# A change to a kernel

A Trainium2 kernel in raw Bass. Each change is traced through the code before it is run; then its result is given, and at the end why.

## The inputs

The reference program's inputs, by name, type and shape:

~~~text
L0_attn_x: float32 [8, 256, 128]
L0_attn_Wq: float32 [128, 128]
L0_attn_bq: float32 [128]
L0_attn_Wkd: float32 [128, 64]
L0_attn_bkd: float32 [64]
L0_attn_Wku: float32 [32, 256]
L0_attn_bku: float32 [256]
L0_attn_Wo: float32 [128, 128]
L0_attn_bo: float32 [128]
L0_ffn_shared_w1: float32 [512, 128]
L0_ffn_shared_b1: float32 [512]
L0_ffn_shared_w2: float32 [128, 512]
L0_ffn_shared_b2: float32 [128]
L0_ffn_router_w: float32 [8, 128]
L0_ffn_router_b: float32 [8]
L0_ffn_spec_w1: float32 [8, 512, 128]
L0_ffn_spec_b1: float32 [8, 512]
L0_ffn_spec_w2: float32 [8, 128, 512]
L0_ffn_spec_b2: float32 [8, 128]
L0_c: float32 [8, 128]
L0_wmod: float32 [128, 768]
L1_attn_alpha: float32 [1, 1, 128]
L1_attn_fc_w: float32 [128, 128]
L1_attn_fc_b: float32 [128]
L1_attn_fc_r_w: float32 [128, 128]
L1_attn_fc_r_b: float32 [128]
L1_attn_fc_i_w: float32 [128, 128]
L1_attn_fc_i_b: float32 [128]
L1_attn_fc_gate_w: float32 [128, 128]
L1_attn_fc_gate_b: float32 [128]
L1_attn_norm_w: float32 [128]
L1_attn_norm2_w: float32 [128]
L1_attn_mlp_gate_w: float32 [384, 128]
L1_attn_mlp_gate_b: float32 [384]
L1_attn_mlp_fc_w: float32 [384, 128]
L1_attn_mlp_fc_b: float32 [384]
L1_attn_out_w: float32 [128, 384]
L1_attn_out_b: float32 [128]
L1_ffn_Wg: float32 [128, 8]
L1_ffn_W1: float32 [8, 128, 256]
L1_ffn_W3: float32 [8, 128, 256]
L1_ffn_W2: float32 [8, 256, 128]
L1_c: float32 [8, 128]
L1_wmod: float32 [128, 768]
~~~

## The kernel

This version passes the check below. Parts that the changes do not touch are left out, as marked.

~~~python
import concourse.bass as bass
from concourse import mybir
from contextlib import ExitStack
TOK, D, BATCHES, SEQ = 2048, 128, 8, 256
BLK, NBLK = 512, 4
HEADS, HD, GROUPS = 16, 8, 4
UNITS = BATCHES * GROUPS
E0, F0 = 9, 512
E1, F1 = 8, 256
SCALE = HD ** -0.5
MASKED = -1e30
VECS = dict(bo=1, bq=4, q_sign=1, q_keep=1, k_keep=1, b1=4 * E0, b2=E0, pb=4, gb=3, fb=3,
            outb=1, alpha=1, norm=1, norm2=1, bkd=1, c=16, prio=8,
            w_sign=1, w_keep=1, lat_sign=1, lat_keep=1)
# ... lines 15 to 23 left out
def build(nc, xT, wmod, vecs, mats, kmats, rows, w0, w1, comb0, comb1, outT):
# ... lines 25 to 27 left out
    with ctx:
# ... lines 29 to 32 left out
        def f(ap):
            return ap.bitcast(f32)
        def blk(tile, t, n=BLK):
            return tile[:, t * n:(t + 1) * n]
# ... lines 37 to 43 left out
        RA = sb("RA", [128, 8192], r32)
# ... lines 45 to 66 left out
        PS = ctx.enter_context(nc.psum_tensor("PS", [128, 8, 512], f32))
        def vec(name, i=0):
            return V[:, VAT[name] + i:VAT[name] + i + 1]
# ... lines 70 to 82 left out
        LAT = RA[0:98, 3072:5120]
        KMS = RA[0:98, 5120:5760]
        KMR = RA[0:98, 5760:6400]
        LATR = RA[0:98, 6400:7936].rearrange("p (r n) -> p r n", r=3)
        SUM_BANK, VALUE_BANK = (0, 4, 2, 3), (5, 4, 2, 3)
# ... lines 88 to 113 left out
        in_x = [sem(f"in_x{t}") for t in range(NBLK)]
# ... lines 115 to 124 left out
        (proj_done, qk_evac, qx_ready, s_done, max_done, mp_ready, mt_done, qm_ready, st_done,
         exp_done, pv_done, ot_done, su_done, ls_done, rsx_done, on_done, vx_ready, wo_done) = map(
            sem, ("proj_done", "qk_evac", "qx_ready", "s_done", "max_done", "mp_ready",
                  "mt_done", "qm_ready", "st_done", "exp_done", "pv_done", "ot_done", "su_done",
# ... lines 129 to 135 left out
        kms_done, sel_psum, lr_done, lr_more, l_done = map(
            sem, ("kms_done", "sel_psum", "lr_done", "lr_more", "l_done"))
# ... lines 138 to 157 left out
        projected = [(p, t) for t in range(NBLK) for p in (0, 1, 3)] + [(2, t) for t in range(NBLK)]
# ... lines 159 to 169 left out
        def _(sp):
            sp.dma_start(V[:, :], vecs).then_inc(in_vec, 16)
            for t in range(NBLK):
# ... lines 173 to 205 left out
            for t in range(NBLK):
                sp.wait_ge(x_upd, 4 * 3 + t + 1)
                sp.dma_start(blk(outT, t), blk(X, t)).then_inc(out_done, 16)
            sp.wait_ge(out_done, 16 * NBLK)
        @block.gpsimd
        def _(gp):
# ... lines 212 to 241 left out
            gp.wait_ge(l_done, 1)
            gp.tensor_scalar(LH[:, :], lm, 1.0, 0.0, ALU.mult, ALU.add).then_inc(l1_split, 1)
            def split_weights(n, e, slot, width, staged=WS):
# ... lines 245 to 248 left out
                gp.tensor_tensor(out=WL[:, slot, 0:width], in0=staged[:, 0:width], in1=f(WH[:, slot, 0:width]),
                                 op=ALU.subtract).then_inc(s["split"], 1)
# ... lines 251 to 256 left out
            def experts(n, ne, width):
# ... lines 258 to 277 left out
                for m in range(24, 32):
# ... lines 279 to 281 left out
                    if m >= 28 and ne == 9:
                        gp.wait_ge(l1_split, 1)
                        part = slice((m - 28) * MATS["l1"] // 4, (m - 27) * MATS["l1"] // 4)
                        gp.tensor_tensor(out=LL[:, part], in0=lm[:, part], in1=f(LH[:, part]), op=ALU.subtract)\
                          .then_inc(l1_split, 1)
            def join(n):
# ... lines 288 to 290 left out
                gp.tensor_tensor(out=QKX[:, n % 4, :, :], in0=QKT[:, :, :], in1=f(QKR), op=ALU.subtract)\
# ... lines 292 to 301 left out
            for t in range(NBLK):
# ... lines 303 to 305 left out
            for t in range(NBLK):
# ... lines 307 to 310 left out
            for t in range(NBLK):
                split_hidden(4, XC, t)
            for t in range(NBLK):
# ... lines 314 to 320 left out
            for t in range(NBLK):
                split_hidden(5, HN, t)
        @block.scalar
        def _(act):
# ... lines 325 to 341 left out
            def norm_stats(k, src):
                act.preload_act_table_set("natural_log_exp_and_others")
                for t in range(NBLK):
# ... lines 345 to 347 left out
                inverse(k, NBLK - 1)
# ... lines 349 to 351 left out
            act.activation(SP[:, 0:1], vec("alpha"), ACT.Abs).then_inc(sp_done, 1)
# ... lines 353 to 357 left out
            for t in range(NBLK):
                act.wait_ge(kd_done, t + 1)
                act.activation(LG[0:64, t * BLK:(t + 1) * BLK], PS[0:64, t, :], ACT.Gelu, bias=vec("bkd")[0:64, :])\
                   .then_inc(lat_done, 1)
            def evac_proj(n, g):
# ... lines 363 to 367 left out
                act.activation(QKT[:, 0, :], PS[:, 6, 0:256], ACT.Identity,
                               bias=KEPT[:, g:g + 1], scale=vec("q_keep")).then_inc(qk_evac, 1)
                act.activation(QKR[:, 0, :], PS[:, 6, 0:256], ACT.Identity,
                               bias=SIGNED[:, g:g + 1]).then_inc(qk_evac, 1)
                act.activation(QKT[:, 1, :], PS[:, 6, 256:512], ACT.Copy, scale=vec("k_keep")).then_inc(qk_evac, 1)
# ... lines 373 to 399 left out
            def rounded_latents(t):
                act.wait_ge(sel_psum, t + 1)
                if t == 3:
                    act.wait_ge(l_done, 1)
                act.activation(LATR[:, t % 3, :], PS[0:98, SUM_BANK[t], :], ACT.Copy, scale=vec("lat_sign")[0:98, :])\
                   .then_inc(lr_more, 1)
            act.preload_act_table_set("natural_log_exp_and_others")
            evac_proj(0, 0)
            for t in range(1, NBLK):
# ... lines 409 to 484 left out
            def gates1(which):
                for i, (p, t) in enumerate(projected):
                    if p in which:
                        act.wait_ge(p1_psum, i + 1)
                        func = (ACT.Sigmoid, ACT.Sigmoid, ACT.Gelu)[p]
                        act.activation(blk((R_, I_, GATE)[p], t), PS[:, i % 8, :], func, bias=vec("pb", p))\
# ... lines 491 to 518 left out
            for t in range(1, NBLK):
# ... lines 520 to 523 left out
            for t in range(NBLK):
                for c in range(3):
# ... lines 526 to 529 left out
                    act.activation(GG[:, c, :], PS[:, c, :], ACT.Gelu, bias=vec("gb", c)).then_inc(gg_done, 1)
# ... lines 531 to 578 left out
        def _(dve):
            def centre(k, t):
                dve.wait_ge(mean_done, 4 * centred(k) + t + 1)
                dve.tensor_tensor(out=blk(XC, t), in0=blk(X, t), in1=PS[:, mean_bank(k, t), :], op=ALU.subtract)\
                   .then_inc(cen_done, 1)
            def normalise(k, t):
                layer, which = k // 2 if k < 5 else 1, {0: 0, 1: 1, 2: 0, 5: 1}[k]
                dve.wait_ge(rstd_done, norm_at(k, t) + 1)
                dve.tensor_tensor(out=blk(HN, t), in0=blk(XC, t), in1=blk(STAT, t), op=ALU.mult)\
                   .then_inc(nrm_done, 1)
                dve.wait_ge(nrm_done, norm_at(k, t) + 1)
                for b in (2 * t, 2 * t + 1):
                    dve.tensor_scalar(blk(HN, b, SEQ), blk(HN, b, SEQ), MC[:, layer, which, b:b + 1],
                                      MOD[:, layer, 3 * which, b:b + 1], ALU.mult, ALU.add)\
                       .then_inc(hn_done, 1)
            def rms(k, src, weight, t):
                dve.wait_ge(rstd_done, norm_at(k, t) + 1)
                dve.scalar_tensor_tensor(out=blk(XC, t), in0=blk(src, t), scalar=vec(weight),
                                         in1=blk(STAT, t), op0=ALU.mult, op1=ALU.mult)\
                   .then_inc(nrm_done, 1)
            def rest(k, src, t):
                dve.wait_ge(hh_done, 4 * split_at(k) + t + 1)
                dve.tensor_tensor(out=blk(HL, t), in0=blk(src, t), in1=f(blk(HH, t)), op=ALU.subtract)\
# ... lines 602 to 630 left out
            def route1():
# ... lines 632 to 639 left out
                link(dve.tensor_tensor(out=lg, in0=logits, in1=each(m1), op=ALU.subtract))
# ... lines 641 to 646 left out
                link(dve.tensor_tensor(out=e2, in0=e2, in1=each(m2), op=ALU.subtract))
# ... lines 648 to 650 left out
                dve.wait_ge(s["exps"], 1)
                link(dve.tensor_scalar(den, ODDS[:, :], 0.5, 0.5, ALU.mult, ALU.add))
                link(dve.tensor_tensor(out=e, in0=k2, in1=k1, op=ALU.subtract))
                link(dve.tensor_tensor(out=e, in0=e, in1=each(den), op=ALU.mult))
                dve.tensor_tensor(out=COMB[:, :, 0:8], in0=k1, in1=e, op=ALU.add).then_inc(s["comb"], 1)
            def largest():
                s = moe[0]
                dve.memset(COMB[:, :, 8:9], 1.0).then_inc(s["comb"], 1)
                dve.wait_ge(in_rows, 16)
                dve.wait_ge(s["logits"], 1)
                dve.tensor_tensor(out=lg, in0=logits, in1=ROWS[:, 128:136].unsqueeze(1).to_broadcast([128, 16, 8]),
                                  op=ALU.add).then_inc(s["rstep"], 1)
                dve.wait_ge(s["rstep"], 1)
                dve.tensor_reduce(m1, lg, axis=AX.X, op=ALU.max).then_inc(s["rstep"], 1)
            def first_equal():
                s = moe[0]
                dve.wait_ge(s["rstep"], 2)
                dve.tensor_tensor(out=k1, in0=lg, in1=each(m1), op=ALU.is_equal).then_inc(s["rstep"], 1)
                dve.wait_ge(s["rstep"], 3)
                dve.tensor_tensor(out=k1, in0=k1, in1=prio, op=ALU.mult).then_inc(s["rstep"], 1)
                dve.wait_ge(s["rstep"], 4)
                dve.tensor_reduce(km1, k1, axis=AX.X, op=ALU.max).then_inc(s["rstep"], 1)
            def second_largest():
                s = moe[0]
                dve.wait_ge(s["rstep"], 5)
                dve.tensor_tensor(out=k1, in0=k1, in1=each(km1), op=ALU.is_equal).then_inc(s["rstep"], 1)
                dve.wait_ge(s["rstep"], 6)
                dve.scalar_tensor_tensor(out=e2, in0=k1, scalar=-3e38, in1=lg, op0=ALU.mult, op1=ALU.add)\
                   .then_inc(s["rstep"], 1)
                dve.wait_ge(s["rstep"], 7)
                dve.tensor_reduce(m2, e2, axis=AX.X, op=ALU.max).then_inc(s["rstep"], 1)
                dve.wait_ge(s["rstep"], 8)
                dve.tensor_tensor(out=den, in0=m2, in1=m1, op=ALU.subtract).then_inc(s["odds"], 1)
                dve.tensor_tensor(out=k2, in0=e2, in1=each(m2), op=ALU.is_equal).then_inc(s["rstep"], 1)
            def second_chosen():
                s = moe[0]
                dve.wait_ge(s["rstep"], 9)
                dve.tensor_tensor(out=k2, in0=k2, in1=prio, op=ALU.mult).then_inc(s["rstep"], 1)
                dve.wait_ge(s["rstep"], 10)
                dve.tensor_reduce(km2, k2, axis=AX.X, op=ALU.max).then_inc(s["rstep"], 1)
                dve.wait_ge(s["rstep"], 11)
                dve.tensor_tensor(out=k2, in0=k2, in1=each(km2), op=ALU.is_equal).then_inc(s["rstep"], 1)
            def shares():
                s = moe[0]
                dve.wait_ge(s["rstep"], 12)
                dve.tensor_tensor(out=e, in0=k2, in1=k1, op=ALU.subtract).then_inc(s["rstep"], 1)
                dve.tensor_tensor(out=w, in0=k1, in1=k2, op=ALU.add).then_inc(s["rstep"], 1)
                dve.wait_ge(s["rstep"], 14)
                dve.wait_ge(s["exps"], 1)
                dve.tensor_tensor(out=e, in0=e, in1=each(ODDS[:, :]), op=ALU.mult).then_inc(s["rstep"], 1)
                dve.wait_ge(s["rstep"], 15)
                dve.tensor_tensor(out=w, in0=w, in1=e, op=ALU.add).then_inc(s["rstep"], 1)
                dve.wait_ge(s["rstep"], 16)
                dve.tensor_scalar(COMB[:, :, 0:8], w, 0.5, None, ALU.mult).then_inc(s["comb"], 1)
            def moe_scale(s, m, m0):
                bias = V[:, VAT["b2"] + m // 4:VAT["b2"] + m // 4 + 1]
                pair = m // 8
                slot = m0 // 4 % 2
                dve.wait_ge(s["y"], m + 1)
                dve.wait_ge(s[f"wb_in{slot}"], 16 * (pair + 1))
                if m0 >= 2:
                    dve.wait_ge(s["acc"], m - 1)
                t = m0 % 4
                dve.scalar_tensor_tensor(out=YW[:, m0 % 2, :], in0=PS[:, 4 + m0 % 4, :], scalar=bias,
                                         in1=WB[:, slot, t * BLK:(t + 1) * BLK], op0=ALU.add, op1=ALU.mult)\
                   .then_inc(s["ymul"], 1)
            dve.memset(LG[64:65, :], 1.0).then_inc(latent_one, 1)
            dve.wait_ge(in_vec, 16)
            for t in range(NBLK):
                centre(0, t)
            bias = V[:, VAT["bq"]:VAT["bq"] + 4]
            dve.tensor_scalar(KEPT[:, :], bias, vec("q_keep"), None, ALU.mult).then_inc(qk_bias, 1)
            dve.tensor_scalar(SIGNED[:, :], bias, vec("q_sign"), -1.0, ALU.mult, ALU.mult).then_inc(qk_bias, 1)
            dve.wait_ge(flipped, 2)
            dve.tensor_scalar(KMR[:, 0:640], KM[:, 0:640], vec("w_sign")[0:98, :], None, ALU.mult).then_inc(kms_done, 1)
            dve.wait_ge(kms_done, 1)
            dve.scalar_tensor_tensor(out=KMS[:, 0:640], in0=KM[:, 0:640], scalar=vec("w_keep")[0:98, :], in1=f(KMR[:, 0:640]),
                                     op0=ALU.mult, op1=ALU.subtract).then_inc(kms_done, 1)
            dve.wait_ge(mod_psum, 1)
            mp = PS[:, 7, 0:96].rearrange("p (l i b) -> p l i b", l=2, i=6)
            dve.tensor_copy(MOD[:, :, :, :], mp).then_inc(mod_done, 1)
            dve.tensor_scalar(MC[:, :, :, :], mp[:, :, 1::3, :], 1.0, None, ALU.add).then_inc(mod_done, 1)
            dve.wait_ge(mod_done, 2)
            gates = MOD[:, :, 2::3, :]
            dve.tensor_scalar(GS[:, :, :, :], gates, 0.0, 2.0, ALU.is_ge, ALU.mult).then_inc(gate_done, 1)
            for layer in range(2):
                dve.scalar_tensor_tensor(out=GA[:, layer, :, :], in0=gates[:, layer, :, :], scalar=-1.0,
                                         in1=gates[:, layer, :, :], op0=ALU.mult, op1=ALU.max)\
                   .then_inc(gate_done, 1)
            dve.wait_ge(gate_done, 3)
            dve.tensor_scalar(GA[:, :, :, :], GA[:, :, :, :], 0.25, None, ALU.max).then_inc(gate_done, 1)
            dve.wait_ge(gate_done, 4)
            dve.scalar_tensor_tensor(out=MG[:, :, :, :].rearrange("p l w b -> p (l w b)"),
                                     in0=GS[:, :, :, :].rearrange("p l w b -> p (l w b)"), scalar=-1.0,
                                     in1=GA[:, :, :, :].rearrange("p l w b -> p (l w b)"),
                                     op0=ALU.add, op1=ALU.mult).then_inc(gate_done, 1)
            for t in range(NBLK):
                normalise(0, t)
            def latents(t):
                if t == 0:
                    dve.wait_ge(sel_psum, 1)
                    dve.tensor_scalar(LATR[:, 0, :], PS[0:98, 0, :], vec("lat_sign")[0:98, :], None, ALU.mult)\
                       .then_inc(lr_done, 1)
                    dve.wait_ge(lr_done, 1)
                else:
                    dve.wait_ge(lr_more, t)
                dve.scalar_tensor_tensor(out=blk(LAT, t), in0=PS[0:98, SUM_BANK[t], :], scalar=vec("lat_keep")[0:98, :],
                                         in1=f(LATR[:, t % 3, :]), op0=ALU.mult, op1=ALU.subtract).then_inc(l_done, 1)
            latents(0)
            def all_values(j):
                dve.wait_ge(v_psum, j + 1)
                dve.tensor_tensor(out=VALL[:, 4 * j:4 * j + 4, :],
                                  in0=PS[:, VALUE_BANK[j], :].rearrange("p (i c) -> p i c", i=4),
                                  in1=ROWS[:, 0:128].unsqueeze(1).to_broadcast([128, 4, 128]), op=ALU.add)\
                   .then_inc(vall_done, 1)
            nmv = NM[:, :].rearrange("p (q j) -> p q j", q=2)
            def maxima(n, n0, h):
                if h == 0 and n0 >= 1:
                    dve.wait_ge(mp_ready, 2 * n)
                for j in range(2):
                    dve.wait_ge(s_done, 4 * n + 2 * h + j + 1)
                    for q, (first, width) in enumerate(((0, 128), (128, 256))):
                        mm = dve.tensor_tensor_reduce(
                            out=MASKED_S[:, q, j, 0:width], in0=PS[:, j, first:first + width], in1=MQ[:, 256 - width:256],
                            scale=-1.0, scalar=-MASKED, op0=ALU.add, op1=ALU.min,
                            accum_out=NM[:, 4 * q + 2 * h + j:4 * q + 2 * h + j + 1])
                    mm.then_inc(max_done, 1)
            def spread_max(n, n0):
                dve.wait_ge(max_done, 4 * n + 4)
                if n0 >= 1:
                    dve.wait_ge(mt_done, n)
                dve.tensor_copy(MP[:, :, 24::32], nmv).then_inc(mp_ready, 1)
                dve.wait_ge(mp_ready, 2 * n + 1)
                dve.tensor_tensor(out=f(MP[:, :, 25::32]), in0=nmv, in1=f(MP[:, :, 24::32]),
                                  op=ALU.subtract).then_inc(mp_ready, 1)
            def with_max(n, n0):
                dve.wait_ge(mt_done, n + 1)
                if n0 >= 2:
                    dve.wait_ge(st_done, 2 * n - 2)
                dve.tensor_tensor(out=QM[:, n0 % 2, :], in0=f(QX[:, n0 % 4, :]), in1=PS[:, 7, 256:512], op=ALU.add)\
                   .then_inc(qm_ready, 1)
            def spread_sum(n, n0):
                if n0 == 0:
                    dve.wait_ge(ot_done, n + 1)
                dve.stream_shuffle(SU[:, n0 % 2, :], OT[:, n0 % 2, :], [16] * 32).then_inc(su_done, 1)
            def divide(n, n0, it):
                dve.wait_ge(rsx_done, n + 1)
                if n0 + 1 < UNITS:
                    dve.wait_ge(ot_done, n + 2)
                if n0 >= 1:
                    dve.wait_ge(on_done, n)
                dve.tensor_tensor(out=ON[:, n0 % 4, bass.ds((2 * it + n0 // 4) * SEQ, SEQ)],
                                  in0=OT[:, n0 % 2, :], in1=SU[:, n0 % 2, :], op=ALU.mult).then_inc(on_done, 1)
            def place_values(b, b0):
                for kt in range(2):
                    own = VALL[:, bass.ds(2 * b + kt, 1), :].rearrange("p a (h c) -> p (a h) c", c=8)
                    dve.tensor_copy(values_of(b0, kt, 0, 8), own).then_inc(vx_ready, 1)
            def attended(t):
                dve.wait_ge(wo_done, t + 1)
                for b in (2 * t, 2 * t + 1):
                    dve.tensor_scalar(blk(XC, b, SEQ), PS[:, 6, (b % 2) * SEQ:(b % 2 + 1) * SEQ], vec("bo"),
                                      MG[:, 0, 0, b:b + 1], ALU.add, ALU.mult).then_inc(y_scaled, 1)
                dve.wait_ge(y_scaled, 2 * t + 2)
                dve.tensor_tensor(out=blk(X, t), in0=blk(X, t), in1=blk(XC, t), op=ALU.add).then_inc(x_upd, 1)
            def step(n0, it=0):
                n = n0 + 8 * it
                if n0 + 1 < UNITS:
                    maxima(n + 1, n0 + 1, 1)
                    spread_max(n + 1, n0 + 1)
                if n0 >= 3:
                    divide(n - 3, n0 - 3, it)
                if n0 >= 2:
                    spread_sum(n - 2, n0 - 2)
                if n0 % 4 == 0 and n0 > 0:
                    place_values(2 * it + n0 // 4, n0 // 4)
                if n0 + 1 < UNITS:
                    with_max(n + 1, n0 + 1)
                if n0 + 2 < UNITS:
                    maxima(n + 2, n0 + 2, 0)
                if n0 + 3 >= UNITS:
                    attended(n0 - 29)
            dve.wait_ge(sp_done, 3)
            dve.scalar_tensor_tensor(out=SP[:, 3:4], in0=vec("alpha"), scalar=0.0, in1=SP[:, 2:3],
                                     op0=ALU.max, op1=ALU.add).then_inc(sp_done, 1)
            dve.wait_ge(sp_done, 4)
            dve.tensor_scalar(SP[:, 3:4], SP[:, 3:4], -8.0, None, ALU.mult).then_inc(sp_done, 1)
            dve.wait_ge(ident_done, 9)
            dve.wait_ge(in_rows, 16)
            latents(1)
            latents(2)
            maxima(0, 0, 0)
            latents(3)
# ... lines 843 to 863 left out
            normalise(1, 0)
            normalise(1, 1)
            attended(3)
            normalise(1, 2)
# ... lines 868 to 871 left out
            normalise(1, 3)
# ... lines 873 to 885 left out
            def lower0(m, m0, between=None):
                for c in range(4):
# ... lines 888 to 892 left out
                    dve.tensor_tensor(out=GL[:, m0 % 2, c, :], in0=G[:, c, :], in1=f(GH[:, m0 % 2, c, :]),
                                      op=ALU.subtract).then_inc(s["lo"], 1)
# ... lines 895 to 912 left out
            normalise(2, 0)
            normalise(2, 1)
            centre(2, 3)
            rms(3, HN, "norm", 0)
            normalise(2, 2)
            rest(3, XC, 0)
            rms(3, HN, "norm", 1)
            normalise(2, 3)
# ... lines 921 to 925 left out
            for t in range(NBLK):
# ... lines 927 to 929 left out
                dve.scalar_tensor_tensor(out=blk(HS, t), in0=PS[:, i % 8, :], scalar=vec("pb", 3),
# ... lines 931 to 934 left out
            def square_less_one(t):
# ... lines 936 to 939 left out
                dve.tensor_scalar(blk(SA, t), blk(SA, t), 1.0, 1.0, ALU.min, ALU.subtract).then_inc(sa_done, 1)
# ... lines 941 to 976 left out
            def mlp_mid(t):
                for c in range(3):
# ... lines 979 to 982 left out
                    dve.scalar_tensor_tensor(out=PF[:, c, :], in0=PS[:, 3 + c, :], scalar=vec("fb", c),
                                             in1=GG[:, c, :], op0=ALU.add, op1=ALU.mult).then_inc(pf_done, 1)
                for c in range(3):
                    i = 3 * t + c
                    dve.wait_ge(ph_done, i + 1)
                    dve.tensor_tensor(out=GL[:, t % 2, c, :], in0=PF[:, c, :], in1=f(GH[:, t % 2, c, :]),
                                      op=ALU.subtract).then_inc(pl_done, 1)
            def mlp_out(t):
                dve.wait_ge(z_psum, t + 1)
                dve.scalar_tensor_tensor(out=blk(XC, t), in0=PS[:, 6 + t % 2, :], scalar=vec("outb"),
# ... lines 993 to 1007 left out
            normalise(5, 0)
            centre(5, 3)
            normalise(5, 1)
            rest(5, HN, 0)
            normalise(5, 2)
            rest(5, HN, 1)
            normalise(5, 3)
# ... lines 1015 to 1033 left out
            def lower1(m, c):
# ... lines 1035 to 1037 left out
                dve.tensor_tensor(out=GL[:, m % 2, c, :], in0=G[:, c, :], in1=f(GH[:, m % 2, c, :]),
                                  op=ALU.subtract).then_inc(s1["lo"], 1)
            def lower_weights1(e):
                dve.wait_ge(s1["split"], 2 * e + 1)
                dve.tensor_tensor(out=WL[:, e % 2, 0:768], in0=WS[:, 0:768], in1=f(WH[:, e % 2, 0:768]),
                                  op=ALU.subtract).then_inc(s1["split"], 1)
# ... lines 1044 to 1056 left out
            for t in range(NBLK):
# ... lines 1058 to 1064 left out
        def _(pe):
# ... lines 1066 to 1113 left out
            for t in range(NBLK):
# ... lines 1115 to 1132 left out
            def three_rows(t):
# ... lines 1134 to 1137 left out
                pe.matmul(PS[0:98, SUM_BANK[t], :], KM[0:65, 640:738], blk(LG, t), start=True, stop=True).then_inc(sel_psum, 1)
            def warm(count):
                for _ in range(count):
                    pe.matmul(PS[:, 7, :], KMS[:, 0:128], KMS[:, 0:512], start=True, stop=True)
# ... lines 1142 to 1144 left out
            warm(3)
# ... lines 1146 to 1151 left out
            def project(n, n0, it):
# ... lines 1153 to 1156 left out
                pe.matmul(PS[:, 6, 256:512], KMS[:, 128 * g:128 * g + 128], LAT[:, cols], start=True, stop=True)\
# ... lines 1158 to 1175 left out
            def scores_t(n, n0, h):
                g = n0 % 4
                if h == 0:
                    if isinstance(n, int) and n == 0:
                        pe.wait_ge(vall_done, 4)
                    pe.wait_ge(qm_ready, n + 1)
                if n0 >= 1:
                    pe.wait_ge(exp_done, 2 * n - 1 + h)
                for j in range(2):
                    r = slice(64 * h + 32 * j, 64 * h + 32 * j + 32)
                    bank = 2 + 2 * h + j
                    pe.matmul(PS[:, bank, 0:256], KX[r, g, 0:128], QM[r, n0 % 2, :], start=True, stop=False)
                    pe.matmul(PS[:, bank, 256:384], KX[r, g, 128:256], QM[r, n0 % 2, 128:256],
                              start=False, stop=False)
                for j in range(2):
                    mm = pe.matmul(diagonal(2 + 2 * h + j), IDB[:, :], mask(MKK), start=False, stop=True)
                mm.then_inc(st_done, 1)
            def values(n, n0, it):
                pe.wait_ge(exp_done, 2 * n + 2)
                pe.wait_ge(vx_ready, 2 * (2 * it + n0 // 4) + 2)
                if n0 >= 1:
                    pe.wait_ge(ot_done, n)
                if n0 + 2 < UNITS:
                    pe.wait_ge(qm_ready, n + 3)
                own = [slice(32 * (4 * (n0 % 4) + j), 32 * (4 * (n0 % 4) + j) + 32) for j in range(4)]
                for j in range(4):
                    pe.matmul(PS[32 * j:32 * j + 32, 7, 0:256], VX[:, n0 // 4 % 2, 0, own[j]],
                              PR[:, n0 % 2, j, 0:256], start=True, stop=False)
                for j in range(4):
                    mm = pe.matmul(PS[32 * j:32 * j + 32, 7, 128:256], VX[:, n0 // 4 % 2, 1, own[j]],
                                   PR[:, n0 % 2, j, 256:384], start=False, stop=True)
                mm.then_inc(pv_done, 1)
            def out_proj(t):
                pe.wait_ge(on_done, 8 * t + 8)
                if t == 0:
                    pe.wait_ge(qk_evac, 4 * UNITS)
                else:
                    pe.wait_ge(y_scaled, 2 * t)
                for g in range(4):
                    mm = pe.matmul(PS[:, 6, :], mat("wo", g), ON[:, g, t * BLK:(t + 1) * BLK],
                                   start=(g == 0), stop=(g == 3))
                mm.then_inc(wo_done, 1)
            def maxima_t(n, n0):
                pe.wait_ge(mp_ready, 2 * n + 2)
                if n0 >= 3:
                    pe.wait_ge(ot_done, n - 2)
                for q in range(2):
                    mm = pe.transpose(PS[:, 7, 256 + 128 * q:384 + 128 * q], f(MP[:, q, :]), IDF[:, :])
                mm.then_inc(mt_done, 1)
            def step(n0, it=0):
                n = n0 + 8 * it
                if n0 + 1 < UNITS:
                    scores(n + 1, n0 + 1, 1)
                scores_t(n, n0, 0)
                scores_t(n, n0, 1)
                if n0 + 3 < UNITS:
                    project(n + 3, n0 + 3, it)
                else:
                    out_proj(n0 - 29)
                if n0 + 1 < UNITS:
                    maxima_t(n + 1, n0 + 1)
                if n0 + 2 < UNITS:
                    scores(n + 2, n0 + 2, 0)
                if n0 >= 1:
                    values(n - 1, n0 - 1, it)
            pe.wait_ge(flipped, 4)
            pe.wait_ge(l_done, 1)
            project(0, 0, 0)
            for t in range(1, NBLK):
                three_rows(t)
            pe.wait_ge(ident_done, 9)
            pe.wait_ge(mod_done, 2)
            pe.wait_ge(l1_split, 1)
            warm(5)
            scores(0, 0, 0)
            project(1, 1, 0)
            scores(0, 0, 1)
            warm(2)
            project(2, 2, 0)
            maxima_t(0, 0)
            scores(1, 1, 0)
            for i in range(16):
                if i % 4 == 0:
                    pe.wait_ge(l_done, i // 4 + 1)
                mm = pe.matmul(PS[:, VALUE_BANK[i // 4], 128 * (i % 4):128 * (i % 4) + 128],
# ... lines 1261 to 1266 stand in the diff
            for n in range(1, 4):
                step(n)
            with pe.Fori(0, 3) as it:
                for u in range(8):
                    step(4 + u, it)
            for n in range(28, UNITS):
                step(n)
            mean(1, 0)
            mean(1, 1)
            values(31, 31, 0)
            mean(1, 2)
            variance(1, 0)
            variance(1, 1)
            out_proj(3)
            variance(1, 2)
            pe.wait_ge(ot_done, UNITS)
            s = moe[0]
            def hidden0(m, m0, c):
                slot, t = m0 // 4 % 2, m0 % 4
                w = slice(128 * c, 128 * c + 128)
                if m0 < 4:
                    pe.wait_ge(hl_done, m0 + 1)
                if m0 == 0:
                    pe.wait_ge(cen_done, 8)
                else:
                    pe.wait_ge(s["act"], 2 * (4 * m - 3 + c))
                three(PS[:, c, :], WH[:, slot, w], WL[:, slot, w], blk(HH, t), blk(HL, t), True, True)\
                    .then_inc(s["h"], 1)
            def output0(m, m0, c):
                slot = m0 // 4 % 2
                w = slice(512 + 128 * c, 640 + 128 * c)
                pe.wait_ge(s["lo"], 4 * m + c + 1)
                if c == 0 and m0 >= 4:
                    pe.wait_ge(s["ymul"], m - 3)
                elif c == 0 and m0 >= 2:
                    pe.wait_ge(s["ct"], 1 + m0)
                mm = three(PS[:, 4 + m0 % 4, :], WH[:, slot, w], WL[:, slot, w], GH[:, m0 % 2, c, :],
                           GL[:, m0 % 2, c, :], c == 0, c == 3)
                if c == 3:
                    mm.then_inc(s["y"], 1)
            def step0(m, m0, e_next, ahead=True, between=None):
                if ahead and m0 % 4 == 3:
                    pe.wait_ge(s["split"], 2 * e_next + 2)
                for c in range(4):
                    if ahead:
                        hidden0(m + 1, m0 + 1, c)
                    output0(m, m0, c)
                    if between:
                        between(c)
            def routes_between(c):
                if c < 2:
                    route_out(0, E0, 2 * c)
                    route_out(0, E0, 2 * c + 1)
            router(0, 0)
            router(0, 1)
            mean(1, 3)
            router(0, 2)
            variance(1, 3)
            pe.wait_ge(s["split"], 2)
            for c in range(4):
                hidden0(0, 0, c)
            router(0, 3)
            step0(0, 0, 1)
            step0(1, 1, 1, between=routes_between)
            for m in range(2, 8):
                step0(m, m, m // 4 + 1)
            with pe.Fori(1, 4) as it:
                for u in range(8):
                    step0(8 * it + u, 8 + u, 2 * it + u // 4 + 1)
            step0(32, 32, 8)
            step0(33, 33, 8)
            def means_between(c):
                if c == 1:
                    mean(2, 1)
                elif c == 3:
                    variance(2, 0)
                    mean(2, 2)
            step0(34, 34, 8)
            mean(2, 0)
            step0(35, 35, 8, ahead=False, between=means_between)
# ... lines 1347 to 1370 left out
            for t in range(1, NBLK):
# ... lines 1372 to 1374 left out
            for t in range(NBLK):
# ... lines 1376 to 1466 left out
def layouts(inputs):
# ... lines 1468 to 1501 left out
    put("lat_sign", np.repeat(np.array([-1, 1, -1, -1], f4), [32, 32, 32, 2]))
    put("lat_keep", np.repeat(np.array([0, 1, 0, 0], f4), [32, 32, 32, 2]))
# ... lines 1504 to 1551 left out
~~~

## The check

Each version is built for the chip and then run in the instruction-level simulator with its race detector on. The run must end, and the outputs must be finite and agree with the reference within bounds. A version can fail by a data race, a semaphore race, a deadlock, NaN or inf, wrong values, a read of memory that it has not written, or a refusal by the build. The simulator fills memory that was never written with NaN and refuses most reads of bytes that still belong to an earlier tile.

## Change 1, to the kernel above

~~~diff
--- before.py
+++ after.py
@@ -731,6 +731,19 @@
             dve.tensor_copy(MOD[:, :, :, :], mp).then_inc(mod_done, 1)
             dve.tensor_scalar(MC[:, :, :, :], mp[:, :, 1::3, :], 1.0, None, ALU.add).then_inc(mod_done, 1)
             dve.wait_ge(mod_done, 2)
+            for t in range(NBLK):
+                normalise(0, t)
+            def latents(t):
+                if t == 0:
+                    dve.wait_ge(sel_psum, 1)
+                    dve.tensor_scalar(LATR[:, 0, :], PS[0:98, 0, :], vec("lat_sign")[0:98, :], None, ALU.mult)\
+                       .then_inc(lr_done, 1)
+                    dve.wait_ge(lr_done, 1)
+                else:
+                    dve.wait_ge(lr_more, t)
+                dve.scalar_tensor_tensor(out=blk(LAT, t), in0=PS[0:98, SUM_BANK[t], :], scalar=vec("lat_keep")[0:98, :],
+                                         in1=f(LATR[:, t % 3, :]), op0=ALU.mult, op1=ALU.subtract).then_inc(l_done, 1)
+            latents(0)
             gates = MOD[:, :, 2::3, :]
             dve.tensor_scalar(GS[:, :, :, :], gates, 0.0, 2.0, ALU.is_ge, ALU.mult).then_inc(gate_done, 1)
             for layer in range(2):
@@ -744,19 +757,6 @@
                                      in0=GS[:, :, :, :].rearrange("p l w b -> p (l w b)"), scalar=-1.0,
                                      in1=GA[:, :, :, :].rearrange("p l w b -> p (l w b)"),
                                      op0=ALU.add, op1=ALU.mult).then_inc(gate_done, 1)
-            for t in range(NBLK):
-                normalise(0, t)
-            def latents(t):
-                if t == 0:
-                    dve.wait_ge(sel_psum, 1)
-                    dve.tensor_scalar(LATR[:, 0, :], PS[0:98, 0, :], vec("lat_sign")[0:98, :], None, ALU.mult)\
-                       .then_inc(lr_done, 1)
-                    dve.wait_ge(lr_done, 1)
-                else:
-                    dve.wait_ge(lr_more, t)
-                dve.scalar_tensor_tensor(out=blk(LAT, t), in0=PS[0:98, SUM_BANK[t], :], scalar=vec("lat_keep")[0:98, :],
-                                         in1=f(LATR[:, t % 3, :]), op0=ALU.mult, op1=ALU.subtract).then_inc(l_done, 1)
-            latents(0)
             def all_values(j):
                 dve.wait_ge(v_psum, j + 1)
                 dve.tensor_tensor(out=VALL[:, 4 * j:4 * j + 4, :],
@@ -1261,6 +1261,8 @@
                                LAT[:, 128 * i:128 * i + 128], KMS[:, 512:640], start=True, stop=True)
                 if i % 4 == 3:
                     mm.then_inc(v_psum, 1)
+            pe.wait_ge(qm_ready, 1)
+            warm(6)
             step(0)
             pe.wait_ge(qm_ready, 2)
             keep_clock(4)
~~~

### Trace

1. The diff, hunk by hunk.
 - Hunks 1 and 2 (DVE): `normalise(0, t)` for four t, the definition of `latents`, and `latents(0)` now stand between `dve.wait_ge(mod_done, 2)` and the gate chain. The chain writes GS, GA and MG and counts `gate_done` to 5. Also touched: HN, XC, STAT, MC, MOD, LATR slot 0, LAT block 0, PS bank 0, `nrm_done`, `hn_done`, `lr_done`, `l_done`.
 - Hunk 3 (PE): before `step(0)`, `pe.wait_ge(qm_ready, 1)` and `warm(6)`, which makes six matmuls into all of PS bank 7 from KMS.

2. Names moved by hunks 1 and 2. `latents` is now defined earlier and is used later by `latents(1)` to `latents(3)`, still after its definition. `gates = MOD[:, :, 2::3, :]` is first used in its own moved-down chain. Each instruction appears once, with its old operands, so no operand legality changes.

3. Inputs of `normalise(0, t)`. It reads MC and MOD, whose writes increment `mod_done` twice. `dve.wait_ge(mod_done, 2)` still precedes it. The multiply waits `rstd_done`, and the in-place scale waits `nrm_done` at `norm_at(0, t) + 1`. The counts are the same because no other `nrm_done` increment moved across it.

4. Inputs of `latents(0)`. It waits `sel_psum` 1, reads bank 0, writes LATR slot 0 and waits `lr_done` 1. The second instruction then writes LAT block 0 and raises `l_done` to 1. None of these waits named `gate_done`, so nothing it needs stayed behind.

5. Inputs of the gate chain. GS and GA read MOD under the same `mod_done` 2. Neither `normalise` nor `latents` writes MOD. GS brings `gate_done` to 1 and the two GA writes bring it to 3. `wait_ge(gate_done, 3)` guards the in-place max with 0.25, and `wait_ge(gate_done, 4)` guards MG. The chain is closed in itself.

6. Is MG complete before its first printed reader, `attended(0)` at n0 = 29? That reader has no printed `gate_done` wait. DVE is strict FIFO, and after MG there come many waits on later DVE results, such as `dve.wait_ge(max_done, 4 * n + 4)` in `spread_max`. Those need later instructions of the same queue to finish, so MG is long written. The removed proximity to `lr_done` is replaced by these.

7. Could the later gates deadlock? The chain now sits behind `sel_psum` 1 and `rstd_done`. A cycle would need PE or ACT to wait `gate_done` before three_rows(0) or the statistics. The printed PE lines wait `mod_done`, `flipped`, `l_done`, `ident_done` and `l1_split`, none of them on gates. The parts of ACT, GpSimd and PE before that point are partly left out, as are the tile declarations that could alias GS or GA.

8. Bank 7 before `warm(6)`. Readers so far are the `mp` reads by DVE, closed by `pe.wait_ge(mod_done, 2)` before `warm(5)`, and `with_max(0)`, which reads `PS[:, 7, 256:512]`, the output of `maxima_t(0)`. Can warm destroy the transposed maxima before they are read? `with_max` attaches `qm_ready` to that reading instruction, and the new wait needs 1, which only n = 0 can provide first. The read is over when the warm matmuls start, so neither lost data nor a bank collision arises.

9. Bank 7 after it. The next transpose is `maxima_t(1)` inside `step(0)`, behind warm in PE order. `with_max(1)` waits `mt_done` 2, so it reads only after that transpose. `values(0)` comes in `step(1)` and begins with `start=True` on each quadrant, and PSUM writes of PE land in issue order. No accumulation group is open in bank 7 here: the value products use banks 5, 4, 2 and 3.

10. Operands of warm. KMS covers 98 partitions of RA columns 5120 to 5759. It is written by DVE under `kms_done` 2, before `latents(0)` in the DVE queue. PE waited `l_done` 1 and then read KMS in `project`. Nothing printed rewrites KMS, and `project(31)` still needs it. The form matches `warm(5)`.

11. Can `pe.wait_ge(qm_ready, 1)` hang? `with_max(0)` needs `mt_done` 1, from `maxima_t(0)` already issued. Formerly PE reached the same demand in `scores_t(0, 0, 0)` after `scores(1, 1, 1)` only, so a hang would need DVE to wait for that product before `with_max(0)`. The printed `step(0)` on DVE does `maxima(1, 1, 1)` first and then only `with_max(1)`, so `with_max(0)` belongs to the prologue (left-out lines 843 to 863). `scores(1, 1, 0)`, scores 0 and all four `v_psum` increments are issued before the new wait.

12. Weighing. The riskiest new access is warm's write of bank 7 over the maxima, closed by `pe.wait_ge(qm_ready, 1)` on the reader's own increment. The residue is an unseen `gate_done` waiter or alias, and the hidden DVE prologue. The forecast is a pass.

Verdict before the run: it passes the check (chance of passing: 92 in 100).

### Result

The version passed the check.

## Why change 1 passed

A near version failed with a data race:

~~~text
PsumBankConflict: PSUM bank conflict (core 0): PE WRITE(PS) and the earlier DVE READ(PS) both use PSUM bank 7, partitions 0-31, and nothing orders them: the earlier instruction is DVE instruction #54 and engine PE is only synchronized with DVE instructions through #53.
Prior Instruction I-2283 : DVE TensorTensor wait:S[mt_done]>=1 out=[dt.float32r@RA_set+2048:[[8192, 128], [1, 256]]] in=[dt.float32@RA_set:[[8192, 128], [1, 256]], dt.float32@PS_set+3840:[[4096, 128], [1, 256]]] op=AluOpType.add  update:S[qm_ready]++1
[cut]
~~~

From that version to this one:

~~~diff
--- before.py
+++ after.py
@@ -732,4 +732,17 @@
             dve.tensor_scalar(MC[:, :, :, :], mp[:, :, 1::3, :], 1.0, None, ALU.add).then_inc(mod_done, 1)
             dve.wait_ge(mod_done, 2)
+            for t in range(NBLK):
+                normalise(0, t)
+            def latents(t):
+                if t == 0:
+                    dve.wait_ge(sel_psum, 1)
+                    dve.tensor_scalar(LATR[:, 0, :], PS[0:98, 0, :], vec("lat_sign")[0:98, :], None, ALU.mult)\
+                       .then_inc(lr_done, 1)
+                    dve.wait_ge(lr_done, 1)
+                else:
+                    dve.wait_ge(lr_more, t)
+                dve.scalar_tensor_tensor(out=blk(LAT, t), in0=PS[0:98, SUM_BANK[t], :], scalar=vec("lat_keep")[0:98, :],
+                                         in1=f(LATR[:, t % 3, :]), op0=ALU.mult, op1=ALU.subtract).then_inc(l_done, 1)
+            latents(0)
             gates = MOD[:, :, 2::3, :]
             dve.tensor_scalar(GS[:, :, :, :], gates, 0.0, 2.0, ALU.is_ge, ALU.mult).then_inc(gate_done, 1)
@@ -745,17 +758,4 @@
                                      in1=GA[:, :, :, :].rearrange("p l w b -> p (l w b)"),
                                      op0=ALU.add, op1=ALU.mult).then_inc(gate_done, 1)
-            for t in range(NBLK):
-                normalise(0, t)
-            def latents(t):
-                if t == 0:
-                    dve.wait_ge(sel_psum, 1)
-                    dve.tensor_scalar(LATR[:, 0, :], PS[0:98, 0, :], vec("lat_sign")[0:98, :], None, ALU.mult)\
-                       .then_inc(lr_done, 1)
-                    dve.wait_ge(lr_done, 1)
-                else:
-                    dve.wait_ge(lr_more, t)
-                dve.scalar_tensor_tensor(out=blk(LAT, t), in0=PS[0:98, SUM_BANK[t], :], scalar=vec("lat_keep")[0:98, :],
-                                         in1=f(LATR[:, t % 3, :]), op0=ALU.mult, op1=ALU.subtract).then_inc(l_done, 1)
-            latents(0)
             def all_values(j):
                 dve.wait_ge(v_psum, j + 1)
@@ -1262,4 +1262,5 @@
                 if i % 4 == 3:
                     mm.then_inc(v_psum, 1)
+            pe.wait_ge(qm_ready, 1)
             warm(6)
             step(0)
~~~

The fragile place is PSUM bank 7. `maxima_t(0)` puts the transposed maxima in columns 256 to 511, and DVE's `with_max(0)` reads them as `PS[:, 7, 256:512]`. The added `warm(6)` writes the whole bank with `pe.matmul(PS[:, 7, :], ...)`. `pe.wait_ge(qm_ready, 1)` stands directly before it, and `qm_ready` is raised by the reading instruction itself, so the read is complete before the first warm matmul.

The near version has `warm(6)` without that wait, and its gate chain still stands before `normalise`; otherwise it is the kernel above, which passes. Its message names I-2283, a DVE add waiting `mt_done` 1, reading `PS_set+3840` and raising `qm_ready`. Offset 3840 is 7 × 512 + 256, so this is `with_max(0)`. PE was synchronized only through DVE instruction #53, and the read is #54. The PE instruction is cut from the message, but `warm(6)` is all that the near version adds to the passing kernel, so its matmuls are the unordered write.

The deciding rule comes from the message, and the Trainium skill's PSUM page agrees: two engines on one bank and quadrant need ordering. That page also says a collision raises an error on the chip and can corrupt reads.

The moved gate chain keeps its `mod_done` 2 input and its own `gate_done` waits at 3 and 4. `normalise` and `latents` name no gate semaphore.

The trace in hindsight. The forecast was right. Step 8 decided it: it asked whether warm could overwrite the maxima before `with_max(0)` read them, and closed that with the reader's own increment. Recounted: `gate_done` reaches 5, `with_max(1)` waits `mt_done` 2, and `attended(0)` falls at n0 = 29. Steps 7 and 11 rested partly on left-out lines: possible `gate_done` waiters and aliases, and the DVE prologue that calls `with_max(0)`. The pass settles in the simulator that neither the move nor the new wait deadlocks or races; a chip run is not run. The near message shows that `with_max(0)` does wait `mt_done` 1 and raise `qm_ready`, as step 8 assumed.

To carry over. When filler matmuls are added to a PSUM bank that another engine still reads, find the last read of that bank and check that the matmul engine is ordered after it, as here by a wait on the increment attached to that very instruction.
